# A change to a kernel

A Trainium2 kernel in raw Bass. Each change is traced through the code before it is run; then its result is given, and at the end why.

## The inputs

From the reference program:

~~~python
kernel_name = 'mk_xattn_ffn_d1_seqx_r4_39b0d5'
~~~

The reference program's inputs, by name, type and shape:

~~~text
x: float32 [2, 1024, 256]
ctx_1024: float32 [2, 64, 256]
fside_BxS2_0: float32 [2, 64]
L0_xattn_in_proj_weight: float32 [768, 256]
L0_xattn_in_proj_bias: float32 [768]
L0_xattn_out_proj_weight: float32 [256, 256]
L0_xattn_out_proj_bias: float32 [256]
L0_ffn_gate_w: float32 [8, 256]
L0_ffn_expert_bias: float32 [8]
L0_ffn_w1: float32 [8, 256, 704]
L0_ffn_w2: float32 [8, 704, 256]
L0_ffn_w3: float32 [8, 256, 704]
~~~

## The kernel

This version passes the check below. Parts that the changes do not touch are left out, as marked.

~~~python
from contextlib import ExitStack
import concourse.bass as bass
from concourse import mybir
ALU = mybir.AluOpType
ACT = mybir.ActivationFunctionType
F32 = mybir.dt.float32
F16 = mybir.dt.float16
I32 = mybir.dt.int32
AX = mybir.AxisListType
P = 128
LN_EPS = 1e-5
TINY = 1.2e-38
def xattn_moe(nc, x, ctx_in, abundance, w_in, b_in, w_out, b_out, gate_w, expert_bias, w1, w2, w3, out):
    B, N, D = x.shape
    S2 = ctx_in.shape[1]
    HD = 16
    H = D // HD
    E, _, F = w1.shape
    KD = D // P
    KF = (F + P - 1) // P
    FL = F - (KF - 1) * P
    UT = N // P
    T = B * UT
    TOK = B * N
    SL = H * S2
    HS = SL // 2
    TOPK = 2
    J = (TOK * TOPK + E * (P - 1)) // P
    NOUT = HD + 1
    W13 = KD * F
    W2H = KF // 2 * D
    HALF = W13 + W2H
    WE = 2 * HALF
    FH = F // 2
    XR = D + E
    assert B == 2 and KD == 2 and E == 8 and UT == 8 and KF == 6 and FL == P // 2
    with ExitStack() as stack:
        def sb(name, shape, dt=F32):
            return stack.enter_context(nc.sbuf_tensor(name, shape, dt))
        def sem(name):
            return stack.enter_context(nc.semaphore(name))
        table = nc.dram_tensor("table", [TOK, XR], F32, kind="Internal").ap()
        acc = nc.dram_tensor("acc", [TOK + P, D], F32, kind="Internal").ap()
        table_v = table.rearrange("(b u p) d -> b u p d", b=B, p=P)
        acc_v = acc[0:TOK, :].rearrange("(b u p) d -> b u p d", b=B, p=P)
        w_hi = sb("w_hi", [P, E * WE], F16)
        w_lo = sb("w_lo", [P, E * WE], F16)
        ARENA = T * D + B * KD * SL
        arena = sb("arena", [P, ARENA])
        stage = [[sb(f"stage_w13_{i}", [P, W13]) for i in range(2)], [sb(f"stage_w2_{i}", [P, W2H]) for i in range(2)]]
        class Region:
            def __init__(self, base, start=0):
                self.base, self.at = base, start
            def __call__(self, cols, dt=F32):
                words = cols if dt != F16 else (cols + 1) // 2
                assert self.at + words <= self.base.shape[-1], (self.at, words)
                a = self.base[:, self.at:self.at + words]
                self.at += words
                return a if dt == F32 else a.bitcast(dt)
        take = Region(arena)
        xs = take(T * D).rearrange("p (t d) -> p t d", t=T)
        kb_hi, kb_lo = (take(2 * B * HS, F16).rearrange("p (c b n) -> p c b n", c=2, b=B) for _ in range(2))
        wq_hi, wq_lo = (take(KD * D, F16).rearrange("p (k n) -> p k n", k=KD) for _ in range(2))
        xT_hi, xT_lo = take(KD * P, F16), take(KD * P, F16)
        qT_hi, qT_lo = ([take(2 * P, F16) for _ in range(2)] for _ in range(2))
        take = Region(w_hi[:, (E - 1) * WE:E * WE].bitcast(F32))
        prob = [take(SL) for _ in range(2)]
        take = Region(w_lo[:, (E - 1) * WE:E * WE].bitcast(F32))
        probT = [take(SL) for _ in range(2)]
        xn = [sb(f"xn{i}", [P, D]) for i in range(2)]
        xn2 = [sb(f"xn2{i}", [P, D]) for i in range(2)]
        take = Region(arena)
        oneh_b = take(T * TOPK * P, F16).rearrange("p (n s) -> p n s", s=P)
        oneh_a = take(T * TOPK * J).rearrange("p (n j) -> p n j", j=J)
        val_a = take(T * TOPK * (J + 1), F16).rearrange("p (n j) -> p n j", j=J + 1)
        count_w = take(E * T).rearrange("p (e t) -> p e t", e=E)
        assert take.at <= T * D
        take = Region(arena, T * D)
        rank_w = take(T * E * E).rearrange("p (t e f) -> p t e f", t=T, e=E)
# ... lines 80 to 92 left out
        EARLY = T - 4
        take = Region(arena)
        LC = (KF - 1) * P
        hid = [take(KF * P) for _ in range(2)]
        sil = [take(F) for _ in range(2)]
        hT_hi = [take(KF * P, F16) for _ in range(2)]
        hT_lo = [take(LC, F16) for _ in range(2)]
        y_sb = [take(D) for _ in range(2)]
# ... lines 101 to 109 left out
        ones16 = sb("ones16", [P, P], F16)
# ... lines 111 to 121 left out
        woT = sb("woT", [P, KD, D])
        v_blk = sb("v_blk", [P, B, 8, 2 * NOUT])
        beta = sb("beta", [P, B, SL], F16)
        bo16 = sb("bo16", [P, D], F16)
        ebias = sb("ebias", [P, E])
        take = Region(w_hi[:, 3 * WE:(E - 1) * WE].bitcast(F32))
# ... lines 128 to 131 left out
        wvT = take(KD * D).rearrange("p (k n) -> p k n", k=KD)
        kT_hi, kT_lo = (take(2 * B * S2, F16).rearrange("p (c b s) -> p c b s", c=2, b=B) for _ in range(2))
        ctxD = take(KD * B * P).rearrange("p (k b r s) -> p k b r s", k=KD, b=B, r=2)
        kT = take(2 * B * P).rearrange("p (c b r s) -> p c b r s", c=2, b=B, r=2)
        gate_n = take(D)[0:E]
        rows6 = take(P)[0:6]
        cols6 = take(6)
        bias_qk, ab_col = cols6[:, 0:4], cols6[:, 4:6]
        bq_blk = take(2 * 8).rearrange("p (c h) -> p c h", c=2)
        bv_row = take(D)[0:1]
        take = Region(w_lo[:, 3 * WE:(E - 1) * WE].bitcast(F32))
        bo_all = take(D)
        ab_log = take(B)
        ab_mask = take(B)
        bias_sum = take(B * H)
        bias_rest = take(B * H)
        bo_rest = take(D)
        bias16 = take(B * H, F16)
        ones_row = take(P)[0:1]
        head_mask = take(8)
        zero_rows = take(D)
        FIRST = 4
        REST = T - FIRST
        st_all = take(T * 6).rearrange("p (t n) -> p t n", t=T)
        mv_all = sb("mv_all", [P, T, 2])
        rs_all = sb("rs_all", [P, T])
        ve_all = sb("ve_all", [P, T])
        nmr_all = sb("nmr_all", [P, T])
        neg_half = sb("neg_half", [P, T])
        st2 = sb("st2", [P, 6])
        mv2 = sb("mv2", [P, 2])
        rs2 = sb("rs2", [P, 1])
        ve2 = sb("ve2", [P, 1])
        nmr2 = sb("nmr2", [P, 1])
        top = sb("top", [P, H])
        o_inv = sb("o_inv", [P, H])
# ... lines 168 to 170 left out
        logits = sb("logits", [P, T, E])
        sel16 = sb("sel16", [P, T, E], F16)
        bank = [stack.enter_context(nc.psum_tensor(f"bank{i}", [P, 512], F32)) for i in range(2)]
        sc_ps = [stack.enter_context(nc.psum_tensor(f"sc{i}", [P, 1024], F32)) for i in range(2)]
        pt_ps2 = stack.enter_context(nc.psum_tensor("ptps", [P, 1024], F32))
        bk6, bk7 = bank
        h1_ps = sc_ps[0][:, :].rearrange("p (c n) -> p c n", c=2)[:, :, 0:FH]
        h3_ps = sc_ps[1][:, :].rearrange("p (c n) -> p c n", c=2)[:, :, 0:FH]
        hT_ps = pt_ps2[:, 0:KF * P]
        names = """consts ctx_load wkv_load wq_load wo_load row_loads bo_load eb_load x_load0 x_load1 w_loads00 w_loads01 w_loads10 w_loads11 xn2_st0 xn2_st1 x2_st0 x2_st1 score_st zero_st
            cols_ps cols_sb ctxT_ps ctx_sb wkT_ps wkT_sb wvT_ps wvT_sb woT_ps woT_sb gT_ps gT_sb kT_ps kT_sb kT16 kb_dve wqT_ps wq_hi_s wq_lo_s
            v_ps v_sb ab_floor ab_mask_s ab_log_s bq_s bias_ps prep_dve bias_parts beta_s bo_s
            ln1_stats ln1_mv ln1_ve ln1_rstd ln1_prod ln1_shift xn_ready xt_ps xt_hi xt_lo q_ps q_hi_s q_lo_s s_ps smax ssub p_exp pt_ps pt_sb
            o_ps o_recip o_norm ot_ps ot_sb attn_ps x2_ready ln2_stats ln2_mv ln2_ve ln2_rstd ln2_shift xn2_ready
            x2t_ps x2t_sb logit_ps logit_sb whi wlo
# ... lines 186 to 193 left out
        def back(u, par, k):
            return u + (par - k) // 2, (par - k) % 2
        def attention_steps(eng, step):
            for t in range(6):
                step(t // 2, t % 2, t)
            with eng.Fori(3, UT - 1) as u:
                step(u, 0, None)
                step(u, 1, None)
            for t in range(T - 2, T + 4):
                step(t // 2, t % 2, t)
        STEPS = T + 4
        STEP_HALVES = [(1, 0), (1, 1), (2, 1)] + [(e, 0) for e in range(2, 7)] + [(3, 1), (4, 1)]
        BESIDE = {4: (5, 1), 14: (6, 1)}
        PIECES = [(0, g, kind, g) for g in range(2) for kind in range(2)]
        AHEAD = len(PIECES)
# ... lines 209 to 215 left out
        LATE = len(PIECES)
        PIECES += [(E - 1, g, kind, 1 - g) for g in range(2) for kind in range(2)]
        assert len({p[:3] for p in PIECES}) == len(PIECES) == 4 * E
        def loop_piece(u, par):
            return 2 * u + par + (at_step[6][0] - 6)
        def rank(n):
            same = [m for m in range(n) if PIECES[m][2:] == PIECES[n][2:]]
            return len(same), same[-1] if same else None
        def piece_columns(n):
            e, g, kind, _ = PIECES[n]
            at = e * WE + g * HALF + kind * W13
            return slice(at, at + (W13, W2H)[kind])
        def loop_columns(u, par):
            return bass.ds((u - 1) * WE + par * W13, (W13, W2H)[par])
        def here(t, lag):
            return t is None or 0 <= t - lag < T
        def expert_steps(eng, step):
            for j in range(3):
                step(j, j % 2)
            with eng.Fori(1, (J - 3) // 2) as v:
                step(2 * v + 1, 1)
                step(2 * v + 2, 0)
            for j in range(J - 2, J + 1):
                step(j, j % 2)
        def carry(eng):
            eng.sem_inc(s["carried_dve" if eng.engine == nc.vector.engine else "carried_pool"], 1)
        def v_bank(b):
            return bk7[:, 0:D] if b == 0 else pt_ps2[:, 512:512 + D]
# ... lines 244 to 246 left out
        def _(sp):
# ... lines 248 to 255 left out
            def load(n, kind=None, expert=None):
# ... lines 257 to 266 left out
                if kind == 0:
                    src = (w1, w3)[g][e]
                    src = src.rearrange("(k p) f -> p k f", p=P) if expert is None else src.rearrange("e (k p) f -> p (e k) f", p=P)
                    sp.dma_start(dst.rearrange("p (k f) -> p k f", k=KD), src).then_inc(loaded, 16)
                    return
                src = w2[e] if expert is None else w2[e].rearrange("e f d -> (e f) d")
                c0 = g * KF // 2 * P
                full = KF // 2 - 1
                sp.dma_start(dst[:, 0:full * D].rearrange("p (c d) -> p c d", c=full),
                             src[c0:c0 + full * P, :].rearrange("(c p) d -> p c d", p=P)).then_inc(loaded, 16)
                c0 += full * P
                for r in range(2):
                    rows = c0 + r * FL if g == 0 else c0
                    sp.dma_start(dst[r * FL:(r + 1) * FL, full * D:W2H], src[rows:rows + FL, :]).then_inc(loaded, 16)
            for n in range(AHEAD):
                load(n)
# ... lines 283 to 325 left out
        def _(pool):
            n_c = [0]
            def const(ins):
                n_c[0] += 1
                ins.then_inc(s["consts"], 1)
                pool.wait_ge(s["consts"], n_c[0])
# ... lines 332 to 355 left out
            def first_scales(a, b, group):
                pool.wait_ge(s["ln1_mv"], b)
                pool.tensor_scalar(ve_all[:, a:b], mv_all[:, a:b, 1], LN_EPS, None, ALU.add).then_inc(s["ln1_ve"], 1)
                pool.wait_ge(s["ln1_ve"], group)
                pool.tensor_tensor(rs_all[:, a:b], ve_all[:, a:b], neg_half[:, a:b], ALU.pow).then_inc(s["ln1_rstd"], 1)
                pool.wait_ge(s["ln1_rstd"], group)
                pool.tensor_tensor(ve_all[:, a:b], mv_all[:, a:b, 0], rs_all[:, a:b], ALU.mult).then_inc(s["ln1_prod"], 1)
                pool.wait_ge(s["ln1_prod"], group)
                pool.tensor_scalar(nmr_all[:, a:b], ve_all[:, a:b], -1.0, None, ALU.mult).then_inc(s["ln1_shift"], 1)
            first_scales(0, FIRST, 1)
            const(pool.iota(iota_p[:, :], pattern=[[1, P]], base=0, channel_multiplier=0,
# ... lines 367 to 382 left out
            for b in range(B):
                pool.tensor_tensor(beta[:, b, :].rearrange("p (h s) -> p h s", h=H),
                                   bias16[:, b * H:(b + 1) * H, None].broadcast_to([P, H, S2]),
                                   key_diag[:, None, :].broadcast_to([P, H, S2]), ALU.mult).then_inc(s["beta_s"], 1)
            def weights_low(number, staged, cols):
                pool.wait_ge(s["whi"], number + 1)
                pool.tensor_tensor(w_lo[:, cols], staged[:, :], w_hi[:, cols], ALU.subtract).then_inc(s["wlo"], 1)
            def piece_low(n):
                kind, buf = PIECES[n][2:]
                weights_low(n, stage[kind][buf], piece_columns(n))
            for n in range(AHEAD):
                piece_low(n)
            def step(u, par, t):
# ... lines 396 to 398 left out
                if here(t, 3):
                    bt = tt - 3
                    pool.wait_ge(s["ln2_mv"], bt + 1)
                    carry(pool)
                    pool.tensor_scalar(ve2[:, :], mv2[:, 1:2], LN_EPS, None, ALU.add).then_inc(s["ln2_ve"], 1)
                    pool.wait_ge(s["ln2_ve"], bt + 1)
                    if t is None or bt >= 1:
# ... lines 406 to 426 left out
            def gather(j, par, dyn):
                col = bass.ds(j, 1) if dyn else slice(j, j + 1)
                pool.tensor_copy(get_now[par][:, :], idx_get[:, col]).then_inc(s["get_idx"], 1)
                pool.wait_ge(s["get_idx"], j + 1)
                carry(pool)
                pool.indirect_dma_start(out=gx[par], out_offset=None, in_=table[:, :],
                                        in_offset=bass.IndirectOffsetOnAxis(ap=get_now[par][:, 0:1], axis=0))\
                    .then_inc(gathered[par], 16)
# ... lines 435 to 458 left out
        def _(act):
            act.dma_start(rows6[0:4, :], b_in[0:4 * P].rearrange("(r p) -> r p", p=P)).then_inc(s["row_loads"], 16)
            for r in range(2):
                act.dma_start(rows6[4:6, r * S2:(r + 1) * S2], abundance).then_inc(s["row_loads"], 16)
            act.dma_start(gate_n[:, :], gate_w).then_inc(s["row_loads"], 16)
            act.dma_start(bv_row[:, :], b_in[2 * D:3 * D].rearrange("(a n) -> a n", a=1)).then_inc(s["row_loads"], 16)
# ... lines 465 to 468 left out
            def weights_high(cols, count, kind, buf):
                loads = 16 if kind == 0 else 48
                act.wait_ge(w_loads[kind][buf], loads * (count + 1))
                act.activation(w_hi[:, cols], stage[kind][buf][:, :], ACT.Copy).then_inc(s["whi"], 1)
            def piece_high(n):
                weights_high(piece_columns(n), rank(n)[0], *PIECES[n][2:])
            act.wait_ge(s["ab_floor"], 1)
            act.activation(ab_log[:, :], ab_log[:, :], ACT.Ln).then_inc(s["ab_log_s"], 1)
            act.wait_ge(s["wkT_ps"], 1)
            act.activation(wkT, sc_ps[0][:, 0:KD * D].rearrange("p (k n) -> p k n", k=KD), ACT.Copy).then_inc(s["wkT_sb"], 1)
            act.wait_ge(s["wvT_ps"], 1)
            act.activation(wvT, sc_ps[0][:, 512:512 + KD * D].rearrange("p (k n) -> p k n", k=KD), ACT.Copy)\
                .then_inc(s["wvT_sb"], 1)
            act.wait_ge(s["wqT_ps"], 1)
            act.activation(wq_hi, sc_ps[0][:, 0:KD * D].rearrange("p (k n) -> p k n", k=KD), ACT.Copy)\
                .then_inc(s["wq_hi_s"], 1)
            act.wait_ge(s["woT_ps"], 1)
            act.activation(woT[:, :, :], pt_ps2[:, 0:2 * D].rearrange("p (k n) -> p k n", k=2), ACT.Copy)\
                .then_inc(s["woT_sb"], 1)
            for b in range(B):
                act.wait_ge(s["v_ps"], b + 1)
                act.wait_ge(s["ab_mask_s"], 1)
                for r in range(2):
                    rows = slice(r * S2, (r + 1) * S2)
                    act.activation(v_blk[rows, b, :, r * NOUT:r * NOUT + HD],
                                   v_bank(b)[rows, :].rearrange("p (j r d) -> p j r d", j=8, r=2)[:, :, r, :], ACT.Identity,
                                   scale=ab_mask[rows, b:b + 1]).then_inc(s["v_sb"], 1)
                    act.activation(v_blk[rows, b, :, r * NOUT + HD:(r + 1) * NOUT],
                                   ab_mask[rows, b:b + 1, None].broadcast_to([S2, 8, 1]), ACT.Copy).then_inc(s["v_sb"], 1)
            def tile(t, tt):
                return xs[:, tt, :] if t is not None else xs[:, bass.ds(tt, 1), :].rearrange("p u d -> p (u d)")
            def ln1(t, tt, par):
                at = slice(tt, tt + 1) if t is not None else bass.ds(tt, 1)
                act.activation(xn[par][:, :], tile(t, tt), ACT.Identity, bias=nmr_all[:, at], scale=rs_all[:, at])\
                    .then_inc(s["xn_ready"], 1)
            def tokens_high(tt):
                act.wait_ge(s["xt_ps"], tt + 1)
                if not isinstance(tt, int) or tt >= 1:
                    act.wait_ge(s["q_ps"], tt)
                act.activation(xT_hi, bk6[:, 0:KD * P], ACT.Copy).then_inc(s["xt_hi"], 1)
            def queries_high(tt, par):
                act.wait_ge(s["q_ps"], tt + 1)
                if not isinstance(tt, int) or tt >= 2:
                    act.wait_ge(s["s_ps"], 2 * (tt - 1))
                act.activation(qT_hi[par], bk7[:, 0:2 * P], ACT.Copy).then_inc(s["q_hi_s"], 1)
            act.wait_ge(s["ln1_shift"], 1)
            ln1(0, 0, 0)
            ln1(1, 1, 1)
            tokens_high(0)
            for n in range(1):
                piece_high(n)
            queries_high(0, 0)
            piece_high(1)
            def step(u, par, t):
                tt = 2 * u + par
                if t == T + 2:
                    act.wait_ge(s["exp_in"], 1)
                    act.activation(r_small[1][:, 0:EARLY, :], r_small[1][:, 0:EARLY, :], ACT.Exp).then_inc(s["exp_out"], 1)
                if here(t, 1):
# ... lines 528 to 557 left out
                if here(t, 2):
                    bt = tt - 2
                    act.wait_ge(s["ot_ps"], bt + 1)
                    if t is None or bt >= 1:
                        act.wait_ge(s["attn_ps"], bt)
                    act.activation(oT[:, :], bk6[:, KD * P:2 * KD * P], ACT.Copy).then_inc(s["ot_sb"], 1)
                if here(t, -1):
                    queries_high(tt + 1, 1 - par)
# ... lines 566 to 582 left out
            def rows_high(j, par):
                act.wait_ge(s["gt_ps"], j + 1)
                if not isinstance(j, int) or j >= 2:
                    act.wait_ge(s["h_ps"], 2 * (j - 1))
                act.activation(gT_hi[par], bk6[:, 0:KD * P], ACT.Copy).then_inc(s["gt_hi"], 1)
            rows_high(0, 0)
            def step(j, par):
# ... lines 590 to 604 left out
        def _(dve):
            def link(ins):
                n_d[0] += 1
                ins.then_inc(s["prep_dve"], 1)
                dve.wait_ge(s["prep_dve"], n_d[0])
            n_d = [0]
            dve.wait_ge(s["cols_ps"], 1)
            dve.tensor_copy(cols6, pt_ps2[:, 0:6]).then_inc(s["cols_sb"], 1)
            dve.wait_ge(s["cols_sb"], 1)
            dve.tensor_scalar(ab_log[:, :], ab_col, TINY, None, ALU.max).then_inc(s["ab_floor"], 1)
            dve.tensor_scalar(ab_mask[:, :], ab_col, 0.0, None, ALU.is_gt).then_inc(s["ab_mask_s"], 1)
            dve.wait_ge(s["consts"], N_CONST_EARLY)
            for c in range(2):
                dve.tensor_scalar(bq_blk[:, c, :], head_mask[:, :], bias_qk[:, c:c + 1], None, ALU.mult)\
                    .then_inc(s["bq_s"], 1)
            dve.wait_ge(s["ctxT_ps"], 1)
            for k in range(KD):
                dve.tensor_copy(ctxD[:, k],
                                bk6[:, k * P:(k + 1) * P].rearrange("p (b s) -> p b s", b=B)[:, :, None, :]
                                .broadcast_to([P, B, 2, S2])).then_inc(s["ctx_sb"], 1)
            dve.wait_ge(s["gT_ps"], 1)
            dve.tensor_copy(gateT[:, :, :], bk7[:, 0:KD * E].rearrange("p (k e) -> p k e", k=KD)).then_inc(s["gT_sb"], 1)
            for c in range(2):
                dve.wait_ge(s["kT_ps"], c + 1)
                dve.tensor_scalar(kT[:, c].rearrange("p b r s -> p (b r s)"), sc_ps[1][:, c * 512:c * 512 + B * P],
                                  bias_qk[:, 2 + c:3 + c], HD ** -0.5, ALU.add, ALU.mult).then_inc(s["kT_sb"], 1)
            dve.wait_ge(s["kT_sb"], 2)
            dve.tensor_copy(kT_hi, kT[:, :, :, 0, :]).then_inc(s["kT16"], 1)
            dve.wait_ge(s["kT16"], 1)
            dve.tensor_tensor(kT_lo, kT[:, :, :, 0, :], kT_hi, ALU.subtract).then_inc(s["kT16"], 1)
            def first_stats(tt):
                if tt < B:
                    dve.wait_ge(s[f"x_load{tt}"], 16)
                dve.bn_stats(st_all[:, tt, :], xs[:, tt, :]).then_inc(s["ln1_stats"], 1)
            def first_moments(a, b):
                dve.wait_ge(s["ln1_stats"], b)
                for tt in range(a, b):
                    dve.bn_aggr(mv_all[:, tt, :], st_all[:, tt, :]).then_inc(s["ln1_mv"], 1)
            for tt in range(FIRST):
                first_stats(tt)
            first_moments(0, FIRST)
            dve.wait_ge(s["kT16"], 2)
            def spread_keys(b):
                for c in range(2):
                    for dst, src in ((kb_hi, kT_hi), (kb_lo, kT_lo)):
                        dve.tensor_tensor(dst[:, c, b, :].rearrange("p (h s) -> p h s", h=8),
                                          src[:, c, b:b + 1, :].broadcast_to([P, 8, S2]),
                                          head_mask[:, :, None].broadcast_to([P, 8, S2]), ALU.mult).then_inc(s["kb_dve"], 1)
            spread_keys(0)
            dve.wait_ge(s["wq_hi_s"], 1)
            dve.tensor_tensor(wq_lo, sc_ps[0][:, 0:KD * D].rearrange("p (k n) -> p k n", k=KD), wq_hi, ALU.subtract)\
                .then_inc(s["wq_lo_s"], 1)
            dve.wait_ge(s["bias_ps"], 1)
            dve.wait_ge(s["ab_log_s"], 1)
            link(dve.tensor_tensor(bias_sum.rearrange("p (b n) -> p b n", b=B),
                                   bk6[:, 0:B * H].rearrange("p (b n) -> p b n", b=B),
                                   ab_log[:, :, None].broadcast_to([P, B, H]), ALU.add))
            link(dve.tensor_copy(bias16, bias_sum))
            link(dve.scalar_tensor_tensor(out=bias_rest, in0=bias16, scalar=low_rows[:, 0:1], in1=bias_sum,
                                          op0=ALU.mult, op1=ALU.add))
            dve.tensor_copy(bias16, bias_rest).then_inc(s["bias_parts"], 1)
            def queries_low(tt, par):
                dve.wait_ge(s["q_hi_s"], tt + 1)
                dve.tensor_tensor(qT_lo[par], bk7[:, 0:2 * P], qT_hi[par], ALU.subtract)\
                    .then_inc(s["q_lo_s"], 1)
            def tokens_low(tt):
                dve.wait_ge(s["xt_hi"], tt + 1)
                dve.tensor_tensor(xT_lo, bk6[:, 0:KD * P], xT_hi, ALU.subtract)\
                    .then_inc(s["xt_lo"], 1)
            tokens_low(0)
            queries_low(0, 0)
            spread_keys(1)
            def tile(t, tt):
                return xs[:, tt, :] if t is not None else xs[:, bass.ds(tt, 1), :].rearrange("p u d -> p (u d)")
            for tt in range(FIRST, FIRST + 4):
                first_stats(tt)
            n_r = [0]
            def rlink(ins):
                n_r[0] += 1
                ins.then_inc(s["route"], 1)
                dve.wait_ge(s["route"], n_r[0])
            score, ex, biased, rank_e, pos = r_small
            def gate_shift(a, b):
                dve.wait_ge(s["logit_sb"], b)
                rlink(dve.tensor_reduce(t_max[:, a:b], logits[:, a:b, :], AX.X, ALU.max))
                dve.tensor_tensor(ex[:, a:b, :], logits[:, a:b, :], t_max[:, a:b, None].broadcast_to([P, b - a, E]),
                                  ALU.subtract).then_inc(s["exp_in"], 1)
            def gate_scores(a, b, group):
                dve.wait_ge(s["exp_out"], group)
                rlink(dve.tensor_reduce(t_sum[:, a:b], ex[:, a:b, :], AX.X, ALU.add))
                rlink(dve.reciprocal(t_sum[:, a:b], t_sum[:, a:b]))
                dve.tensor_tensor(score[:, a:b, :], ex[:, a:b, :], t_sum[:, a:b, None].broadcast_to([P, b - a, E]),
                                  ALU.mult).then_inc(s["scores_in"], 1)
                dve.wait_ge(s["scores_in"], group)
                dve.wait_ge(s["eb_load"], 16)
                rlink(dve.tensor_tensor(biased[:, a:b, :], score[:, a:b, :], ebias[:, None, :].broadcast_to([P, b - a, E]),
                                        ALU.add))
            def beaten(a, b):
                shape = [P, b - a, E, E]
                rlink(dve.tensor_tensor(rank_w[:, a:b], biased[:, a:b, None, :].broadcast_to(shape),
                                        biased[:, a:b, :, None].broadcast_to(shape), ALU.subtract))
                rlink(dve.tensor_tensor(rank_w[:, a:b], rank_w[:, a:b], tie[:, None, :, :].broadcast_to(shape),
                                        ALU.is_gt))
            def ranks(a, b):
                rlink(dve.tensor_reduce(rank_e[:, a:b, :], rank_w[:, a:b], AX.X, ALU.add))
                dve.tensor_scalar(sel16[:, a:b, :], rank_e[:, a:b, :], float(TOPK), None, ALU.is_lt)\
                    .then_inc(s["selected"], 1)
            def step(u, par, t):
                tt = 2 * u + par
                sv = sc_ps[par][:, :].rearrange("p (h n) -> p h n", h=H)
                ov = bk7[:, 0:H * NOUT].rearrange("p (h n) -> p h n", h=H)
                def maxima(c):
                    dve.wait_ge(s["s_ps"], 2 * tt + c + 1)
                    hh = slice(c * H // 2, (c + 1) * H // 2)
                    dve.tensor_reduce(top[:, hh], sv[:, hh, :], AX.X, ALU.max).then_inc(s["smax"], 1)
                if here(t, 3):
                    dve.wait_ge(s["ln2_stats"], tt - 2)
                    if t is None or t >= 4:
                        dve.wait_ge(s["ln2_shift"], tt - 3)
                    carry(dve)
                    dve.bn_aggr(mv2[:, :], st2[:, :]).then_inc(s["ln2_mv"], 1)
                if t == T + 2:
                    gate_scores(0, EARLY, 1)
                    beaten(0, EARLY)
                if here(t, 0):
                    if t is None or t >= 1:
                        dve.wait_ge(s["ssub"], tt)
                    maxima(0)
                if here(t, 2):
                    dve.wait_ge(s["o_ps"], tt - 1)
                    dve.reciprocal(o_inv[:, :], ov[:, :, HD:NOUT].rearrange("p h n -> p (h n)")).then_inc(s["o_recip"], 1)
                if t in (0, 1):
                    for n in range(8 + 4 * t, 12 + 4 * t):
# ... lines 738 to 740 left out
                if here(t, 2):
# ... lines 742 to 745 left out
                    dve.tensor_tensor(o_sb[:, :].rearrange("p (h n) -> p h n", h=H), ov[:, :, 0:HD],
                                      o_inv[:, :, None].broadcast_to([P, H, HD]), ALU.mult).then_inc(s["o_norm"], 1)
                if here(t, -1):
                    tokens_low(tt + 1)
                if t == 1:
                    dve.wait_ge(s["bo_load"], 16)
                    link(dve.tensor_copy(bo16[:, :], bo_all))
                    link(dve.scalar_tensor_tensor(out=bo_rest, in0=bo16[:, :], scalar=low_rows[:, 0:1], in1=bo_all,
                                                  op0=ALU.mult, op1=ALU.add))
                    dve.tensor_copy(bo16[:, :], bo_rest).then_inc(s["bo_s"], 1)
                if here(t, 0):
# ... lines 757 to 760 left out
                    dve.tensor_tensor(prob[par].rearrange("p (h n) -> p h n", h=H), sv,
                                      top[:, :, None].broadcast_to([P, H, S2]), ALU.subtract).then_inc(s["ssub"], 1)
                if here(t, -1):
                    queries_low(tt + 1, 1 - par)
                if t == T + 3:
                    ranks(0, EARLY)
                if here(t, 4):
# ... lines 768 to 771 left out
                    lo = logits[:, bt, :] if t is not None else logits[:, bass.ds(bt, 1), :].rearrange("p u e -> p (u e)")
                    dve.tensor_copy(lo, bk6[:, 0:E]).then_inc(s["logit_sb"], 1)
                if t == T + 1:
                    gate_shift(0, EARLY)
                if here(t, 2):
                    bt = tt - 2
                    dve.wait_ge(s["attn_ps"], bt + 1)
                    xt = tile(t, bt)
                    dve.tensor_tensor(xt, bk6[:, KD * P:2 * KD * P], xt, ALU.add).then_inc(s["x2_ready"], 1)
                    dve.wait_ge(s["x2_ready"], bt + 1)
                    if t is None or bt >= 1:
# ... lines 783 to 811 left out
            NP = T * TOPK
            pa = pos_a[:, :, :].rearrange("p t k -> p (t k)")
            pb = pos_b[:, :, :].rearrange("p t k -> p (t k)")
            def one_hot_b(i):
                nn = slice(i * NP // 2, (i + 1) * NP // 2)
                dve.tensor_tensor(oneh_b[:, nn, :], iota_p[:, None, :].broadcast_to([P, NP // 2, P]),
                                  pb[:, nn, None].broadcast_to([P, NP // 2, P]), ALU.is_equal).then_inc(s["oneh_ready"], 1)
# ... lines 819 to 830 left out
            rlink(dve.tensor_copy(slot_tok[:, :], bk7[:, 64:64 + J]))
            dve.tensor_scalar(idx_get[:, :], slot_tok[:, :], -1.0, 0.0, ALU.add, ALU.max).then_inc(s["get_ready"], 1)
            rlink(dve.tensor_scalar(slot_pad[:, :], slot_tok[:, :], 0.0, pad_row[:, 0:1], ALU.is_equal, ALU.mult))
            dve.scalar_tensor_tensor(out=idx_put[:, :], in0=slot_tok[:, :], scalar=-1.0, in1=slot_pad[:, :],
                                     op0=ALU.add, op1=ALU.add).then_inc(s["put_ready"], 1)
            rlink(dve.tensor_scalar(tile_exp[:, :], tile_exp[:, :], float(E - 1), None, ALU.min))
            rlink(dve.tensor_tensor(tile_oh[:, :, :], iota_p[:, None, 0:E].broadcast_to([P, J, E]),
                                    tile_exp[:, :, None].broadcast_to([P, J, E]), ALU.is_equal))
            dve.tensor_scalar(tile_off[:, :], tile_exp[:, :], float(WE), None, ALU.mult).then_inc(s["experts_ready"], 1)
            dve.wait_ge(s["put_ready"], 1)
            dve.wait_ge(s["experts_ready"], 1)
            def slots(j, par):
                static = isinstance(j, int)
                dve.wait_ge(gathered[par], 16 * ((j - par) // 2 + 1) if static else 8 * (j - par) + 16)
                oh = tile_oh[:, j, :] if static else tile_oh[:, bass.ds(j, 1), :].rearrange("p u e -> p (u e)")
                if not static or j >= 1:
                    dve.wait_ge(s["sc_ready"], j)
                dve.tensor_tensor(score_w[:, :], gx[par][:, D:XR], oh, ALU.mult).then_inc(s["sc_tmp"], 1)
                dve.wait_ge(s["sc_tmp"], j + 1)
                dve.tensor_reduce(slot_score[par][:, :], score_w[:, :], AX.X, ALU.add).then_inc(s["sc_ready"], 1)
                dve.wait_ge(s["gt_hi"], j + 1)
                dve.tensor_tensor(gT_lo[par], bk6[:, 0:KD * P], gT_hi[par], ALU.subtract).then_inc(s["gt_lo"], 1)
            slots(0, 0)
            def step(j, par):
                static = isinstance(j, int)
                if not static or j < J:
                    for a, b, at in ((0, FH, 0), (FH, F, FH), (LC, F, F)):
                        c = a // FH
                        dve.wait_ge(s["silu_done"], 2 * j + c + 1)
                        dve.scalar_tensor_tensor(out=hid[par][:, at:at + b - a], in0=h3_ps[:, c, a - c * FH:b - c * FH],
                                                 scalar=slot_score[par][:, 0:1], in1=sil[par][:, a:b],
                                                 op0=ALU.mult, op1=ALU.mult).then_inc(s["h_ready"], 1)
                    if not static or j + 1 < J:
                        slots(j + 1, 1 - par)
                if not static or j >= 1:
                    q = 1 - par
                    dve.wait_ge(s["y_ps"], j)
                    if not static or j >= 3:
                        dve.wait_ge(s["put_done"], 16 * (j - 2))
                    dve.tensor_copy(y_sb[q], bk7[:, 0:D]).then_inc(s["y_ready"], 1)
                if not static or j < J:
                    dve.wait_ge(s["ht_hi"], j + 1)
# ... lines 873 to 877 left out
        def _(pe):
# ... lines 879 to 887 left out
            for i, done in enumerate(("wkT_ps", "wvT_ps")):
                for k in range(KD):
                    for r in range(2):
                        ins = pe.transpose(sc_ps[0][:, i * 512 + k * D + r * P:i * 512 + k * D + (r + 1) * P],
                                           prep[:, 2 + 2 * i + r, k * P:(k + 1) * P], idt)
                ins.then_inc(s[done], 1)
            for k in range(KD):
                ins = pe.transpose(bk7[:, k * E:(k + 1) * E], gate_n[:, k * P:(k + 1) * P], ident[0:E, 0:E])
            ins.then_inc(s["gT_ps"], 1)
            pe.wait_ge(s["ctx_sb"], KD)
            pe.wait_ge(s["wkT_sb"], 1)
            for c in range(2):
                for k in range(KD):
                    ins = pe.matmul(sc_ps[1][:, c * 512:c * 512 + B * P], wkT[:, k, c * P:(c + 1) * P],
                                    ctxD[:, k].rearrange("p b r s -> p (b r s)"), start=k == 0, stop=k == KD - 1)
                ins.then_inc(s["kT_ps"], 1)
            pe.wait_ge(s["wq_load"], 16)
            for k in range(KD):
                for r in range(2):
                    ins = pe.transpose(sc_ps[0][:, k * D + r * P:k * D + (r + 1) * P], prep[:, r, k * P:(k + 1) * P], idt)
            ins.then_inc(s["wqT_ps"], 1)
            pe.wait_ge(s["wo_load"], 16)
            pe.wait_ge(s["cols_sb"], 1)
            for k in range(KD):
                for r in range(2):
                    ins = pe.transpose(pt_ps2[:, k * D + r * P:k * D + (r + 1) * P], wo_n[:, r, k * P:(k + 1) * P], idt)
            ins.then_inc(s["woT_ps"], 1)
            pe.wait_ge(s["gT_sb"], 1)
            pe.wait_ge(s["wvT_sb"], 1)
            for b in range(B):
                for k in range(KD):
                    pe.matmul(v_bank(b), ctxD[:, k, b].rearrange("p r s -> p (r s)"), wvT[:, k, :], start=k == 0,
                              stop=False)
                pe.matmul(v_bank(b), ones_row[:, :], bv_row[:, :], start=False, stop=True).then_inc(s["v_ps"], 1)
            pe.wait_ge(s["kT_sb"], 2)
            pe.wait_ge(s["bq_s"], 2)
            for b in range(B):
                for c in range(2):
                    ins = pe.matmul(bk6[:, b * H + c * 8:b * H + (c + 1) * 8], kT[:, c, b].rearrange("p r s -> p (r s)"),
                                    bq_blk[:, c, :], start=True, stop=True)
            ins.then_inc(s["bias_ps"], 1)
            def x_transpose(tt, par):
                pe.wait_ge(s["xn_ready"], tt + 1)
                if not isinstance(tt, int) or tt >= 1:
                    pe.wait_ge(s["xt_lo"], tt)
                for k in range(KD):
                    ins = pe.transpose(bk6[:, k * P:(k + 1) * P], xn[par][:, k * P:(k + 1) * P], idt)
                ins.then_inc(s["xt_ps"], 1)
            def queries(tt):
                pe.wait_ge(s["xt_lo"], tt + 1)
                for c in range(2):
                    o = bk7[:, c * P:(c + 1) * P]
                    cc = slice(c * P, (c + 1) * P)
                    for k in range(KD):
                        kk = slice(k * P, (k + 1) * P)
                        pe.matmul(o, wq_hi[:, k, cc], xT_hi[:, kk], start=k == 0, stop=False)
                        pe.matmul(o, wq_hi[:, k, cc], xT_lo[:, kk], start=False, stop=False)
                        ins = pe.matmul(o, wq_lo[:, k, cc], xT_hi[:, kk], start=False, stop=k == KD - 1)
                ins.then_inc(s["q_ps"], 1)
            def scores_half(par, c):
                o = sc_ps[par][:, c * HS:(c + 1) * HS]
                cc = slice(c * P, (c + 1) * P)
                pe.matmul(o, qT_hi[par][:, cc], kb_hi[:, c, par, :], start=True, stop=False)
                pe.matmul(o, qT_hi[par][:, cc], kb_lo[:, c, par, :], start=False, stop=False)
                pe.matmul(o, qT_lo[par][:, cc], kb_hi[:, c, par, :], start=False, stop=False)
                return pe.matmul(o, ones16[:, :], beta[:, par, c * HS:(c + 1) * HS], start=False, stop=True)
            pe.wait_ge(s["bias_parts"], 1)
            x_transpose(0, 0)
            pe.wait_ge(s["wq_lo_s"], 1)
            pe.wait_ge(s["v_sb"], 2 * B)
            queries(0)
            def step(u, par, t):
                tt = 2 * u + par
                if here(t, 0):
                    pe.wait_ge(s["q_lo_s"], tt + 1)
                    if t is None or t >= 2:
                        pe.wait_ge(s["ssub"], tt - 1)
                    elif t == 0:
                        pe.wait_ge(s["kb_dve"], 4)
                        pe.wait_ge(s["beta_s"], 1)
                    elif t == 1:
                        pe.wait_ge(s["kb_dve"], 8)
                        pe.wait_ge(s["beta_s"], 2)
                    scores_half(par, 0).then_inc(s["s_ps"], 1)
                if here(t, 2):
                    bt = tt - 2
                    pe.wait_ge(s["pt_sb"], 2 * (bt + 1))
                    if t is None or bt >= 1:
                        pe.wait_ge(s["o_norm"], bt)
                    else:
                        pe.wait_ge(s["v_sb"], 4 * B)
                    if here(t, 0):
                        pe.wait_ge(s["q_lo_s"], tt + 1)
                    for j in range(8):
                        ins = pe.matmul(bk7[:, j * 2 * NOUT:(j + 1) * 2 * NOUT], probT[par][:, j * P:(j + 1) * P],
                                        v_blk[:, par, j, :], start=True, stop=True)
                    ins.then_inc(s["o_ps"], 1)
                if here(t, -1):
                    if t is None or t >= 3:
                        pe.wait_ge(s["x2_ready"], tt - 2)
                    if t is None or t >= 5:
                        pe.wait_ge(s["logit_sb"], tt - 4)
                    x_transpose(tt + 1, 1 - par)
                if here(t, 4):
                    bt = tt - 4
                    pe.wait_ge(s["xn2_ready"], bt + 1)
                    if t is None or bt >= 1:
                        pe.wait_ge(s["x2t_sb"], bt)
                    for k in range(KD):
                        ins = pe.transpose(pt_ps2[:, k * P:(k + 1) * P], xn2[par][:, k * P:(k + 1) * P], idt)
                    ins.then_inc(s["x2t_ps"], 1)
                if here(t, 0):
                    scores_half(par, 1).then_inc(s["s_ps"], 1)
                if here(t, 2):
                    bt = tt - 2
                    pe.wait_ge(s["o_norm"], bt + 1)
                    if t is None or bt >= 1:
                        pe.wait_ge(s["x2_ready"], bt)
                    if here(t, -1):
                        pe.wait_ge(s["xt_lo"], tt + 2)
                    for k in range(KD):
                        ins = pe.transpose(bk6[:, (KD + k) * P:(KD + k + 1) * P], o_sb[:, k * P:(k + 1) * P], idt)
                    ins.then_inc(s["ot_ps"], 1)
                if here(t, -1):
                    queries(tt + 1)
                if here(t, 1):
                    bt = tt - 1
                    pe.wait_ge(s["p_exp"], bt + 1)
# ... lines 1016 to 1024 left out
                if here(t, 4):
# ... lines 1026 to 1033 left out
                    for k in range(KD):
                        ins = pe.matmul(bk6[:, 0:E], xn2T[:, k * P:(k + 1) * P], gateT[:, k, :],
                                        start=k == 0, stop=k == KD - 1)
                    ins.then_inc(s["logit_ps"], 1)
                if here(t, 2):
# ... lines 1039 to 1043 left out
                    for k in range(KD):
                        pe.matmul(o, oT[:, k * P:(k + 1) * P], woT[:, k, :], start=k == 0, stop=False)
                    pe.matmul(o, shares16[:, :], bo16[:, :], start=False, stop=True).then_inc(s["attn_ps"], 1)
            attention_steps(pe, step)
            pe.wait_ge(s["selected"], 2)
            def earlier_partitions(start):
                ins = pe.matmul(bk6[:, 0:T * E], before_half[:, :], sel16[:, :, :].rearrange("p t e -> p (t e)"),
                                start=start, stop=not start, skip_group_check=True)
                return ins
# ... lines 1053 to 1069 left out
            def x_rows(j, par, j1):
                pe.wait_ge(gathered[par], j1)
                if not isinstance(j, int) or j >= 1:
                    pe.wait_ge(s["gt_lo"], j)
                for k in range(KD):
                    ins = pe.transpose(bk6[:, k * P:(k + 1) * P], gx[par][:, k * P:(k + 1) * P], idt)
                ins.then_inc(s["gt_ps"], 1)
# ... lines 1077 to 1122 left out
N_CONST = 27
N_CONST_EARLY = 18
ROW_DMAS = 5
_INS = ["x", "ctx_1024", "fside_BxS2_0", "L0_xattn_in_proj_weight", "L0_xattn_in_proj_bias",
        "L0_xattn_out_proj_weight", "L0_xattn_out_proj_bias", "L0_ffn_gate_w", "L0_ffn_expert_bias",
        "L0_ffn_w1", "L0_ffn_w2", "L0_ffn_w3"]
def kernel(**inputs):
# ... lines 1130 to 1135 left out
    for name in _INS:
        a = _np.ascontiguousarray(inputs[name])
        arrays[f"in_{name}"] = a
        args.append(nc.dram_tensor(f"in_{name}", a.shape, _mybir.dt.from_np(a.dtype), kind="ExternalInput").ap())
    shape = inputs["x"].shape
    args.append(nc.dram_tensor("out_0", shape, _mybir.dt.float32, kind="ExternalOutput").ap())
# ... lines 1142 to 1145 left out
~~~

## The check

Each version is built for the chip and then run in the instruction-level simulator with its race detector on. The run must end, and the outputs must be finite and agree with the reference within bounds. A version can fail by a data race, a semaphore race, a deadlock, NaN or inf, wrong values, a read of memory that it has not written, or a refusal by the build. The simulator fills memory that was never written with NaN and refuses most reads of bytes that still belong to an earlier tile.

## Change 1, to the kernel above

~~~diff
--- before.py
+++ after.py
@@ -59,7 +59,8 @@
                 return a if dt == F32 else a.bitcast(dt)
         take = Region(arena)
         xs = take(T * D).rearrange("p (t d) -> p t d", t=T)
-        kb_hi, kb_lo = (take(2 * B * HS, F16).rearrange("p (c b n) -> p c b n", c=2, b=B) for _ in range(2))
+        HQ = HS // 2
+        kb_hi, kb_lo = (take(2 * B * HQ, F16).rearrange("p (c b n) -> p c b n", c=2, b=B) for _ in range(2))
         wq_hi, wq_lo = (take(KD * D, F16).rearrange("p (k n) -> p k n", k=KD) for _ in range(2))
         xT_hi, xT_lo = take(KD * P, F16), take(KD * P, F16)
         qT_hi, qT_lo = ([take(2 * P, F16) for _ in range(2)] for _ in range(2))
@@ -149,6 +150,7 @@
         bias16 = take(B * H, F16)
         ones_row = take(P)[0:1]
         head_mask = take(8)
+        half_mask = take(4)
         zero_rows = take(D)
         FIRST = 4
         REST = T - FIRST
@@ -509,7 +511,7 @@
             def queries_high(tt, par):
                 act.wait_ge(s["q_ps"], tt + 1)
                 if not isinstance(tt, int) or tt >= 2:
-                    act.wait_ge(s["s_ps"], 2 * (tt - 1))
+                    act.wait_ge(s["s_ps"], tt - 1)
                 act.activation(qT_hi[par], bk7[:, 0:2 * P], ACT.Copy).then_inc(s["q_hi_s"], 1)
             act.wait_ge(s["ln1_shift"], 1)
             ln1(0, 0, 0)
@@ -617,6 +619,7 @@
             for c in range(2):
                 dve.tensor_scalar(bq_blk[:, c, :], head_mask[:, :], bias_qk[:, c:c + 1], None, ALU.mult)\
                     .then_inc(s["bq_s"], 1)
+            link(dve.tensor_tensor(half_mask[:, :], head_mask[:, 0:4], head_mask[:, 4:8], ALU.add))
             dve.wait_ge(s["ctxT_ps"], 1)
             for k in range(KD):
                 dve.tensor_copy(ctxD[:, k],
@@ -647,9 +650,9 @@
             def spread_keys(b):
                 for c in range(2):
                     for dst, src in ((kb_hi, kT_hi), (kb_lo, kT_lo)):
-                        dve.tensor_tensor(dst[:, c, b, :].rearrange("p (h s) -> p h s", h=8),
-                                          src[:, c, b:b + 1, :].broadcast_to([P, 8, S2]),
-                                          head_mask[:, :, None].broadcast_to([P, 8, S2]), ALU.mult).then_inc(s["kb_dve"], 1)
+                        dve.tensor_tensor(dst[:, c, b, :].rearrange("p (h s) -> p h s", h=4),
+                                          src[:, c, b:b + 1, :].broadcast_to([P, 4, S2]),
+                                          half_mask[:, :, None].broadcast_to([P, 4, S2]), ALU.mult).then_inc(s["kb_dve"], 1)
             spread_keys(0)
             dve.wait_ge(s["wq_hi_s"], 1)
             dve.tensor_tensor(wq_lo, sc_ps[0][:, 0:KD * D].rearrange("p (k n) -> p k n", k=KD), wq_hi, ALU.subtract)\
@@ -714,7 +717,7 @@
                 sv = sc_ps[par][:, :].rearrange("p (h n) -> p h n", h=H)
                 ov = bk7[:, 0:H * NOUT].rearrange("p (h n) -> p h n", h=H)
                 def maxima(c):
-                    dve.wait_ge(s["s_ps"], 2 * tt + c + 1)
+                    dve.wait_ge(s["s_ps"], tt + 1)
                     hh = slice(c * H // 2, (c + 1) * H // 2)
                     dve.tensor_reduce(top[:, hh], sv[:, hh, :], AX.X, ALU.max).then_inc(s["smax"], 1)
                 if here(t, 3):
@@ -944,13 +947,19 @@
                         pe.matmul(o, wq_hi[:, k, cc], xT_lo[:, kk], start=False, stop=False)
                         ins = pe.matmul(o, wq_lo[:, k, cc], xT_hi[:, kk], start=False, stop=k == KD - 1)
                 ins.then_inc(s["q_ps"], 1)
-            def scores_half(par, c):
-                o = sc_ps[par][:, c * HS:(c + 1) * HS]
-                cc = slice(c * P, (c + 1) * P)
-                pe.matmul(o, qT_hi[par][:, cc], kb_hi[:, c, par, :], start=True, stop=False)
-                pe.matmul(o, qT_hi[par][:, cc], kb_lo[:, c, par, :], start=False, stop=False)
-                pe.matmul(o, qT_lo[par][:, cc], kb_hi[:, c, par, :], start=False, stop=False)
-                return pe.matmul(o, ones16[:, :], beta[:, par, c * HS:(c + 1) * HS], start=False, stop=True)
+            def scores(par):
+                for c in range(2):
+                    pe.matmul(sc_ps[par][:, c * HS:(c + 1) * HS], ones16[:, :], beta[:, par, c * HS:(c + 1) * HS],
+                              start=True, stop=False, skip_group_check=True)
+                for turn in range(2):
+                    for q, kb, last in ((qT_hi, kb_hi, False), (qT_hi, kb_lo, False), (qT_lo, kb_hi, True)):
+                        for g in range(2):
+                            c = (turn + g) % 2
+                            rows = slice(g * P // 2, (g + 1) * P // 2)
+                            at = c * HS + g * HQ
+                            ins = pe.matmul(sc_ps[par][:, at:at + HQ], q[par][rows, c * P:(c + 1) * P],
+                                            kb[rows, c, par, :], start=False, stop=last, skip_group_check=True)
+                return ins
             pe.wait_ge(s["bias_parts"], 1)
             x_transpose(0, 0)
             pe.wait_ge(s["wq_lo_s"], 1)
@@ -968,7 +977,7 @@
                     elif t == 1:
                         pe.wait_ge(s["kb_dve"], 8)
                         pe.wait_ge(s["beta_s"], 2)
-                    scores_half(par, 0).then_inc(s["s_ps"], 1)
+                    scores(par).then_inc(s["s_ps"], 1)
                 if here(t, 2):
                     bt = tt - 2
                     pe.wait_ge(s["pt_sb"], 2 * (bt + 1))
@@ -996,8 +1005,6 @@
                     for k in range(KD):
                         ins = pe.transpose(pt_ps2[:, k * P:(k + 1) * P], xn2[par][:, k * P:(k + 1) * P], idt)
                     ins.then_inc(s["x2t_ps"], 1)
-                if here(t, 0):
-                    scores_half(par, 1).then_inc(s["s_ps"], 1)
                 if here(t, 2):
                     bt = tt - 2
                     pe.wait_ge(s["o_norm"], bt + 1)
~~~

### Trace

1. The hunks, in order.
 - Arena: adds `HQ = HS // 2`; `kb_hi`, `kb_lo` lose half their columns, so every later arena view of that Region moves down.
 - `w_lo` scratch: `half_mask = take(4)`; `zero_rows` and `st_all` move up 4 words.
 - `queries_high`: wait on `s_ps` goes from `2 * (tt - 1)` to `tt - 1`.
 - DVE preparation: one extra `link` op writes `half_mask` (semaphore `prep_dve`).
 - `spread_keys`: 4 head columns with `half_mask` instead of 8 with `head_mask`.
 - `maxima`: wait goes from `2 * tt + c + 1` to `tt + 1`.
 - PE: `scores_half` becomes `scores`, with bias matmuls first, then twelve K=64 matmuls in two row halves over both banks of `sc_ps[par]`.
 - PE step: one call and one `s_ps` increment per tile; the later half-1 call is removed.

2. Shapes. `ctxD` packs `r=2` copies of S2 into P, so S2 = 64. D = 256, H = 16, SL = 1024, HS = 512, HQ = 256. With KF = 6 and FL = 64, F = 704, W13 = 1408, W2H = 768, HALF = 2176, WE = 4352.

3. Arena offsets in words past T*D = 4096. Before: `kb_hi` 0–1024, `kb_lo` 1024–2048, wq 2048–2560, xT 2560–2816, qT 2816–3328. After: `kb_hi` 0–512, `kb_lo` 512–1024, `wq_hi` 1024–1280, `wq_lo` 1280–1536, xT 1536–1792, qT 1792–2304. Capacity is 4096, so it fits.

4. Could a later overlay now hit a live operand? `rank_w = take(T * E * E)` covers 0–1024, formerly `kb_hi`, now both kb tensors. Its first printed writer is `beaten(0, EARLY)` at t = 18. `kb_lo` is last read by tile 15's scores at t = 15, and DVE has passed `wait_ge(s["s_ps"], 16)` in `maxima` by then. That overlay is safe.
 What follows `rank_w` stands in lines 80 to 92, left out. Whatever lay at 1024–2048 had to avoid `kb_lo`, live until scores(15). The same range now holds wq, xT and `qT_hi`, whose last reads are queries(15) at t = 14 and scores(15) at t = 15. The `s_ps` count of 16 covers them, since queries(15) comes earlier on PE and its results feed scores(15). The printed routing writes start at `gate_shift` at t = 17. Nothing printed reaches these bytes earlier.

5. `w_lo` scratch, words from 3*WE: `bo_all` 0, `ab_log` 256, `ab_mask` 258, `bias_sum` 260, `bias_rest` 292, `bo_rest` 324, `bias16` 580, `ones_row` 596, `head_mask` 724, `half_mask` 732–736, `zero_rows` 736–992, `st_all` 992–1088. Does the shift carry `st_all` into another weight piece? Expert 3's first half spans HALF = 2176 fp16 = 1088 words, and its second piece covers 704–1088. `st_all` ends exactly at 1088, previously 1084, so `head_mask`, `half_mask`, `zero_rows` and `st_all` remain inside the same pieces as before. The new tensor has the lifetime of `head_mask`: its last reader is again `spread_keys(1)`.

6. Who writes `half_mask` first? `link(dve.tensor_tensor(half_mask[:, :], head_mask[:, 0:4], head_mask[:, 4:8], ALU.add))` follows `dve.wait_ge(s["consts"], N_CONST_EARLY)`, the same wait behind which `bq_blk` reads `head_mask`. `n_d = [0]` is set before it. `link` raises `prep_dve` to 1 and waits for it, so the later `spread_keys` reads landed data; the Vector page's stale same-engine read is closed by that wait. Later links count 2, 3 and so on from the same list, so no constant needs editing. Both inputs start at partition 0, so no quadrant hazard arises.

7. Values. `head_mask` column h selects the 16 rows of head h within the chunk. The sum of columns j and j+4 is 1 on rows of heads j and j+4. Rows 0–63 keep heads 0–3 and rows 64–127 keep heads 4–7. For g = 1, j = 2, the matmul reads rows 64–127, where only head 6 is set, and writes `c * HS + 256 + 128`, which is column 6*64 of chunk c. The head layout in `sv` matches. The old product added only zeros outside those rows, so the contraction loses nothing.

8. Coverage of the loops. Turn 0: g=0 writes c=0 at 0–256, g=1 writes c=1 at 768–1024. Turn 1: g=0 writes c=1 at 512–768, g=1 writes c=0 at 256–512. Each quarter receives hi·hi, hi·lo and lo·hi once, and `beta` once.

9. Accumulation. The PSUM page of the Trainium skill says `first_mm` clears the whole 2 KiB bank's bits and later writes add where bits are set. The `beta` matmul with `start=True` covers all 512 columns of its bank, setting every bit; all others use `start=False`. No second clear occurs in either bank. Each quarter has its own `stop`, on its last matmul, but `last_mm` has no effect, and `skip_group_check=True` is an argument the passing code already uses.

10. Operand legality. fp16 operands with matching partitions 0–63 or 64–127, N = 256, output 128 partitions from 0. Row starts 0 and 64 are among the permitted row positions, and each output stays within a bank.

11. Row tiles: can two write one bank at once? The Trainium skill's PSUM page warns that different row tiles may not access one bank at the same time. Within a turn the pairs are bank 0 and bank 1 alternately. At the turn change the sequence is g=1, c=1 followed directly by g=0, c=1: row tile 64 then row tile 0, both in bank 1 and all quadrants. No wait stands between them. On silicon those may overlap, since the TensorE page describes concurrent row tiles. The columns (768–1024 and 512–768) are disjoint, so no addressed bytes are shared. Whether the check's detector models a TensorE-against-TensorE bank conflict is not shown. This stays an open risk, not closed.

12. Semaphore counts. Tile tt raises `s_ps` to tt+1. `maxima` at tt = 0 waits 1; at tt = 15, 16. `queries_high` at tt = 2 waits 1, meaning tile 0 has finished with `qT_hi[0]`; at tt = 15 waits 14, meaning tile 13. The last matmul carries the increment, and MATMULs complete in program order by the TensorE page, so all fourteen are covered. Lines 528 to 557 and 757 to 760 are left out, so any unseen `s_ps` consumer cannot be examined.

13. Half 1 now runs earlier: are its guards present? `q_lo_s` tt+1 covers both chunks of `qT_lo` and, through `queries_low`, `qT_hi`. `ssub` tt-1 means tile tt-2's subtraction, which reads all of `sv`, is done. At t = 0, `kb_dve` 4 and `beta_s` 1 cover both chunks of b = 0; at t = 1, 8 and 2. Bank reuse from preparation is guarded by `wq_lo_s` and `kT_sb` 2. The removed block carried no wait of its own.

14. Deadlock: scores(tt) needs only `q_lo_s`, `ssub` and preparation, all produced by earlier steps. DVE's `maxima(0)` waits for work that PE issues at the head of the same step. No cycle is added.

15. Weighing. Layout, counts, accumulation and values close. The riskiest new access is the turn change of step 11 on bank 1; the addressed columns are disjoint and PE issues both in order, so the simulated values should hold, but a bank-conflict check across row tiles would report B. The forecast is a pass with that reservation.

Verdict before the run: it passes the check (chance of passing: 72 in 100).

### Result

The version failed with a data race.

~~~text
PsumBankConflict: PSUM bank conflict (core 0): PE WRITE(sc0) and the earlier PE WRITE(sc0) both use PSUM bank 3, partitions 0-31, and nothing orders them: the earlier instruction is PE instruction #57 and engine PE is only synchronized with PE instructions through #49. PSUM collision: two Tensor Engine matmuls from different row tiles (stationary operands at SBUF partitions 64 and 0, tiling mode 64x128) write the same PSUM bank quadrant (partitions 0-127 and 0-127) without ordering. The PE array runs different row tiles of one tiling mode concurrently; on trn2 this is NRT error 1004 (PSUM_COLLISION) at 4 or more fp32 columns per matmul and silently wrong sums at 1-2 columns.
Prior Instruction I-2005 :  PE Matmult out=[dt.float32@sc0_set+768:[[1024, 128], [1, 256]]] in=[dt.float16@arena_set+1057280:[[16384, 64], [1, 256]], dt.float16@arena_set+1060992:[[16384, 64], [1, 128]]] start_tensor_calc=False stop_tensor_calc=True tile_size=(64, 128) tile_position=(64, 0) 
Current Instruction I-2006 :  PE Matmult out=[dt.float32@sc0_set+512:[[1024, 128], [1, 256]]] in=[dt.float16@arena_set+8704:[[16384, 64], [1, 256]], dt.float16@arena_set+11904:[[16384, 64], [1, 128]]] start_tensor_calc=False stop_tensor_calc=False tile_size=(64, 128) tile_position=(0, 0) 
~~~

## Trying a fix

Step 11 found it. I-2005 is turn 0's last matmul, position (64, 0), at `sc0` column 768; I-2006 opens turn 1, position (0, 0), at column 512. Both use bank 3, and PE is synchronized only through #49. Bank 2 has the same slip, rows 0 then 64.

~~~diff
--- before.py
+++ after.py
@@ -185,5 +185,5 @@
             ln1_stats ln1_mv ln1_ve ln1_rstd ln1_prod ln1_shift xn_ready xt_ps xt_hi xt_lo q_ps q_hi_s q_lo_s s_ps smax ssub p_exp pt_ps pt_sb
             o_ps o_recip o_norm ot_ps ot_sb attn_ps x2_ready ln2_stats ln2_mv ln2_ve ln2_rstd ln2_shift xn2_ready
-            x2t_ps x2t_sb logit_ps logit_sb whi wlo
+            x2t_ps x2t_sb logit_ps logit_sb whi wlo s_turn
             route exp_in exp_out silu_table scores_in selected prefix_ps oneh_ready slots_ps get_ready put_ready experts_ready
             get_idx gat0 gat1 put_idx put_done sc_tmp sc_ready gt_ps gt_hi gt_lo h_ps silu_done h_ready ht_ps ht_hi ht_lo
@@ -948,5 +948,5 @@
                         ins = pe.matmul(o, wq_lo[:, k, cc], xT_hi[:, kk], start=False, stop=k == KD - 1)
                 ins.then_inc(s["q_ps"], 1)
-            def scores(par):
+            def scores(tt, par):
                 for c in range(2):
                     pe.matmul(sc_ps[par][:, c * HS:(c + 1) * HS], ones16[:, :], beta[:, par, c * HS:(c + 1) * HS],
@@ -960,4 +960,7 @@
                             ins = pe.matmul(sc_ps[par][:, at:at + HQ], q[par][rows, c * P:(c + 1) * P],
                                             kb[rows, c, par, :], start=False, stop=last, skip_group_check=True)
+                    if turn == 0:
+                        ins.then_inc(s["s_turn"], 1)
+                        pe.wait_ge(s["s_turn"], tt + 1)
                 return ins
             pe.wait_ge(s["bias_parts"], 1)
@@ -978,5 +981,5 @@
                         pe.wait_ge(s["kb_dve"], 8)
                         pe.wait_ge(s["beta_s"], 2)
-                    scores(par).then_inc(s["s_ps"], 1)
+                    scores(tt, par).then_inc(s["s_ps"], 1)
                 if here(t, 2):
                     bt = tt - 2
~~~

The last matmul of turn 0 raises `s_turn`, and PE waits for `tt + 1` before turn 1. Matmuls complete in order, so that count covers both row tiles in both banks. Each tile raises it once, inside the loop as well, and the wait needs only earlier PE work, so no deadlock is added. The risks are one more semaphore, the left-out code that builds `s`, and overlays in lines 80 to 92 that the first fault may have hidden. Chance of passing: 85 in 100.

The patched version passed the check.

The pass confirms that the race behind the message is gone. It does not test the bank 2 crossing alone, and the patched version was not run on a chip. The patch cures the fault: the wait on `s_turn` holds turn 1 until both row tiles of turn 0 have completed. It gives up the overlap between the two turns; the pairing of row tiles within a turn stays.

## Why change 1 failed

The deciding rule is in the PSUM page of the Trainium skill: software must order matmuls from different row tiles of one tiling mode that write one bank × quadrant. A chip would be harmed: the page measured error 1004 at 4 or more fp32 columns, and each write here has 256. Before the change, `scores_half` used all 128 rows, so no second row tile existed.

The trace in hindsight. Step 11 found the exact pair and cited the rule, then left it "an open risk, not closed" because "Whether the check's detector models a TensorE-against-TensorE bank conflict is not shown". Step 15 then forecast a pass on "the addressed columns are disjoint and PE issues both in order". Neither reason protects. The PSUM page gives the hazard by bank × quadrant, not by address. In-order start and completion, used in step 12 for the semaphore, is not exclusion: the TensorE page describes row tiles running concurrently. The same property does make one increment on turn 0's last matmul enough for the wait in the patched version.

Step 11 also passed over the second crossing at the turn change, in the c=0 bank. The layout in step 3 agrees with the message's operand offsets, and the count of fourteen matmuls in step 12 is right.

To carry over. When a matmul is split into row tiles by contraction rows, list row tile and PSUM bank for each matmul, loop turns included. Writes from two row tiles of one tiling mode into one bank × quadrant, with nothing that makes the later wait for the earlier to complete, are a conflict, even at disjoint columns and in issue order.
